# A change to a kernel

A Trainium2 kernel in raw Bass. Each change is traced through the code before it is run; then its result is given, and at the end why.

## The inputs

The reference program's inputs, by name, type and shape:

~~~text
x: float32 [16, 512, 128]
adj: float32 [512, 512]
L0_gnn_node_vec1: float32 [512, 10]
L0_gnn_node_vec2: float32 [10, 512]
L0_gnn_W: float32 [896, 128]
L0_gnn_b: float32 [128]
L1_gnn_W1: float32 [256, 128]
L1_gnn_b1: float32 [256]
L1_gnn_g1: float32 [256]
L1_gnn_be1: float32 [256]
L1_gnn_W2: float32 [128, 256]
L1_gnn_b2: float32 [128]
L1_gnn_g2: float32 [128]
L1_gnn_be2: float32 [128]
L2_gnn_Wg0: float32 [128, 128]
L2_gnn_bg0: float32 [128]
L2_gnn_Wg1: float32 [128, 128]
L2_gnn_bg1: float32 [128]
L2_gnn_Wih: float32 [4, 512, 128]
L2_gnn_Whh: float32 [4, 512, 128]
L2_gnn_bih: float32 [4, 512]
L2_gnn_bhh: float32 [4, 512]
L3_gnn_alpha_train: float32 [512]
L3_gnn_w: float32 [128, 128]
L3_gnn_d: float32 [128]
L3_gnn_fc_in_w: float32 [128, 128]
L3_gnn_fc_in_b: float32 [128]
~~~

## The kernel

This version passes the check below. Parts that the changes do not touch are left out, as marked.

~~~python
from contextlib import ExitStack
from math import comb
import concourse.bass as bass
from concourse import mybir
F32 = mybir.dt.float32
F32R = mybir.dt.float32r
ALU = mybir.AluOpType
ACT = mybir.ActivationFunctionType
AX_X = mybir.AxisListType.X
P = 128
B = 16
N = 512
D = 128
NT = N // P
# ... lines 15 to 17 left out
GB = 2
G = B // GB
# ... lines 20 to 26 left out
def need(eng, sem, value):
    if isinstance(value, int) and value <= 0:
        return
    eng.wait_ge(sem, value)
class Chain:
    def __init__(self, eng, sem):
        self.eng, self.sem, self.base, self.n = eng, sem, 0, 0
    def link(self, ins):
        self.n += 1
        ins.then_inc(self.sem, 1)
        self.eng.wait_ge(self.sem, self.base + self.n)
def f32(ap):
    return ap.bitcast(F32)
def program(nc, x_t, adj_n, adj_t, nv1_t, nv2, l0_w, l0_b, w1_t, bn1, w2_t, bn2, wg, bg0, bg1,
# ... lines 41 to 44 left out
    with ExitStack() as whole:
        def sem(name):
            return whole.enter_context(nc.semaphore(name))
        def sb(name, shape, dt=F32):
            return whole.enter_context(nc.sbuf_tensor(name, shape, dt))
        exponent = whole.enter_context(nc.sbuf_tensor("exponent", [P, 8], F32))
        banks = [whole.enter_context(nc.psum_tensor(f"bank{i}", [P, 512], F32)) for i in range(8)]
        ident = whole.enter_context(nc.sbuf_tensor("ident", [P, P], F32))
# ... lines 53 to 84 left out
    chain.link(nc.vector.scalar_tensor_tensor(out=mv[:, 1, :], in0=mv[:, 1, :], scalar=0.25, in1=mv[:, 1, :],
                                              op0=ALU.mult, op1=ALU.mult))
# ... lines 87 to 102 left out
def matmul3(pe, dst, lhs, rhs, start, stop, **kw):
    (lh, ll), (rh, rl) = lhs, rhs
    pe.matmul(dst, lh, rh, start=start, stop=False, **kw)
    pe.matmul(dst, lh, rl, start=False, stop=False, **kw)
    return pe.matmul(dst, ll, rh, start=False, stop=stop, **kw)
def first_half(nc, sem, banks, ident, exponent, scale2, shift2, x_t, adj_n, adj_t, nv1_t, nv2, l0_w, l0_b,
# ... lines 109 to 111 left out
    with ExitStack() as ctx:
        def sb(name, shape, dt=F32):
            return ctx.enter_context(nc.sbuf_tensor(name, shape, dt))
# ... lines 115 to 170 left out
        AGG = banks[6]
        ZB = [banks[6], banks[7]]
        block = ctx.enter_context(nc.Block())
        def tile(ap, i):
            return ap[:, i * P:(i + 1) * P]
# ... lines 176 to 261 left out
        def _(act):
# ... lines 263 to 286 left out
            def norm(b, par):
# ... lines 288 to 357 left out
        def _(dve):
# ... lines 359 to 375 left out
            for t in range(NT):
                ins = nc.vector.tensor_tensor(diag[:, t, :], tile(adjn[:, t, :], t), ident[:], ALU.mult)
# ... lines 378 to 395 left out
            def ahat():
                dve.wait_ge(pe_setup, 2)
                for t in range(NT):
                    ins = nc.vector.scalar_tensor_tensor(out=adjt[:, t, :], in0=adjt[:, t, :], scalar=dinv[:, t:t + 1],
# ... lines 400 to 406 left out
            def combine(b, par, first):
                for k in (1, 2, 3):
                    for t in (first, first + 1):
                        if k == 1:
                            dve.wait_ge(scaled, NT * b + t + 1)
                        ins = nc.vector.scalar_tensor_tensor(
# ... lines 413 to 496 left out
        def _(pe):
            pe.wait_ge(c_nv, 32)
            for t in range(NT):
                mm = pe.matmul(banks[t][:], tile(nv1s[:], t), nv2s[:], start=True, stop=True)
# ... lines 501 to 516 left out
            def slot(b, par, now, one, two):
# ... lines 518 to 520 left out
                if isinstance(b, int) and b == 0:
                    pe.wait_ge(dinv_spread, 1)
                    for t in range(NT):
                        mm = pe.matmul(tile(banks[7][:], t), ones[:], diag[:, t, :], start=True, stop=True)
                    mm.then_inc(pe_setup, 1)
# ... lines 526 to 532 left out
                if one:
                    if isinstance(b, int) and b == 1:
                        pe.wait_ge(weights_ready, 2)
                    pe.wait_ge(x1_lo, b)
                    need(pe, z_kept, HT * (b - 2) + 1)
                    for t in range(NT):
                        mm = matmul3(pe, AGG[:], (x1h[:, t, :], x1l[:, t, :]), (ahat_h[:, t, :], ahat_l[:, t, :]),
                                     t == 0, t == NT - 1)
                    mm.then_inc(agg_done, 1)
            phase_a(pe, slot)
            def second(b, par):
# ... lines 544 to 546 left out
                need(pe, o2_kept, b - 1)
                for h in range(HT):
                    mm = matmul3(pe, banks[par][:], (w2h[:, h, :], w2l[:, h, :]),
                                 (r_h[:, par, h, :], r_l[:, par, h, :]), h == 0, h == HT - 1)
                mm.then_inc(o2_done, 1)
            second(0, 0)
            second(1, 1)
            with pe.Fori(1, B // 2) as i:
# ... lines 555 to 561 stand in the diff
                x1_dram, o2_dram, x2_dram, out):
    with ExitStack() as ctx:
        def sb(name, shape, dt=F32):
            return ctx.enter_context(nc.sbuf_tensor(name, shape, dt))
        pow_h = sb("pow_h", [P, len(POWERS), NT, N], F32R)
        pow_l = sb("pow_l", [P, len(POWERS), NT, N], F32R)
        e_h, e_l = sb("e_h", [P, BABY, BABY, D], F32R), sb("e_l", [P, BABY, BABY, D], F32R)
# ... lines 569 to 572 left out
        ident_r = sb("ident_r", [P, P], F32R)
# ... lines 574 to 582 left out
        with ExitStack() as early:
            def scratch(name, shape, dt=F32):
                return early.enter_context(nc.sbuf_tensor(name, shape, dt))
            an, at = scratch("an", [P, NT, N]), scratch("at", [P, NT, N])
            nat_h, nat_l = scratch("nat_h", [P, NT, N], F32R), scratch("nat_l", [P, NT, N], F32R)
# ... lines 588 to 593 left out
            bp = scratch("bp", [P, KS, D])
            e = scratch("e", [P, BABY, BABY, D])
            bcols = scratch("bcols", [P, KS, KS])
            vec = scratch("vec", [P, NT, 3])
            vpad = scratch("vpad", [P, BABY, NT, KS])
            vpad_h, vpad_l = scratch("vpad_h", [P, BABY, NT, KS], F32R), scratch("vpad_l", [P, BABY, NT, KS], F32R)
            vec_t = scratch("vec_t", [KS, N])
            bc = scratch("bc", [KS, D])
        gate = [sb(f"gate{i}", [P, N]) for i in range(4)]
        cell = sb("cell", [P, N])
        st_h, st_l = sb("st_h", [P, N], F32R), sb("st_l", [P, N], F32R)
        x3 = sb("x3", [P, GB, NT, D])
# ... lines 606 to 626 stand in the diff
        x3_asked, x3_rooted, x3_shift = (s[k] for k in ("x3_asked", "x3_rooted", "x3_shift"))
        out_asked, out_rooted, out_shift = (s[k] for k in ("out_asked", "out_rooted", "out_shift"))
        x2_hi, x2_lo, h1_hi, h1_lo, gathered, gat_hi, gat_lo = (s[k] for k in ("x2_hi", "x2_lo", "h1_hi", "h1_lo", "gathered", "gat_hi", "gat_lo"))
        weighted, pre0_ready, pre1_ready, h_hi, h_ready = (s[k] for k in ("weighted", "pre0_ready", "pre1_ready", "h_hi", "h_ready"))
        gate_sum, gate_on, cell_ready, tanh_ready = (s[k] for k in ("gate_sum", "gate_on", "cell_ready", "tanh_ready"))
        state_hi, state_ready = s["state_hi"], s["state_ready"]
# ... lines 633 to 638 stand in the diff
        FB = banks[4:6]
        UB = banks[6:8]
        HB = [banks[GATE_BANK[1]], UB[0]]
        out_v = out.rearrange("b (t p) d -> b p t d", p=P)
        def tile(ap, i):
# ... lines 644 to 649 stand in the diff
            first = next(i for i, q in enumerate(PAIRS) if q[0] == p)
            return p, t, j, nw, (N if j is not None else GB * nw), sum(GATES[:c]), first
        def window(ap, c):
            p, t, j, nw, _, _, _ = shape_of(c)
            return ap[:, j, :] if j is not None else ap[:, :, t:p * (nw - 1) + t + 1:p]
# ... lines 655 to 676 stand in the diff
        def step(g, cell_step, pieces, fill, lstm, l3, front, done, const):
            def piece(name):
# ... lines 679 to 682 left out
                if kind in L3_NAMES:
                    if l3:
                        pieces[kind](g - 1, *i)
                elif kind in DONE_NAMES:
# ... lines 687 to 690 left out
            if isinstance(g, int) and g == -1:
                for name in START:
                    if name.startswith("const"):
                        const(int(name.split("_")[1]))
# ... lines 695 to 704 left out
        def run(eng, cell_step, pieces, const, fill, chain=None):
            step(-1, cell_step, pieces, fill, False, False, True, False, const)
            eng.wait_ge(constants_ready, 2)
# ... lines 708 to 723 left out
        def _(sp):
            def prep(g, j):
# ... lines 726 to 729 left out
            def norm(g, j):
# ... lines 731 to 733 left out
            def out_piece(g, j):
                sp.wait_ge(out_ready, GB * g + j + 1)
                sp.dma_start(out_v[GB * g + j], y[:, :, j, :]).then_inc(out_stored[j], 16)
            def last(g, lstm, l3, front):
# ... lines 738 to 744 left out
            def const(i):
# ... lines 746 to 754 left out
        def _(pool):
# ... lines 756 to 760 left out
            def norm(g, j):
# ... lines 762 to 764 left out
            def x3sum(g, j):
                root(x3_norm[j], x3_asked, x3_rooted, GB * g + j + 1)
            def x3split(g, j):
# ... lines 768 to 770 left out
            def last(g, lstm, l3, front):
                if lstm:
                    x3sum(g, 0)
            def outsum(g):
                root(out_norm, out_asked, out_rooted, g + 1)
            def const(i):
# ... lines 777 to 782 left out
        def _(act):
# ... lines 784 to 799 left out
            def prep(g, j):
# ... lines 801 to 803 left out
            def norm(g, j):
# ... lines 805 to 808 left out
                need(act, gathered, 2 * n)
                nc.scalar.copy(node_h[:], x2[:]).then_inc(x2_hi, 1)
            def gather(g, j, conv):
                act.wait_ge(gathered, 2 * (GB * g + j) + conv + 1)
                nc.scalar.copy(gat_h[:], FB[j][:]).then_inc(gat_hi, 1)
            def weight0(g, j):
                act.wait_ge(pre0_ready, GB * g + j + 1)
                nc.scalar.activation(flat(node_h[:]), pre[:, j, :], ACT.Relu).then_inc(h1_hi, 1)
            def x3norm(g, j):
                act.wait_ge(x3_shift, GB * g + j + 1)
                apply(x3_norm[j], [x3[:, j, t, :] for t in range(NT)]).then_inc(x3_ready, 1)
            def x3split(g, j):
                n = GB * g + j
                act.wait_ge(x3_ready, n + 1)
                need(act, power_done, BABY * n)
                nc.scalar.copy(x3h[:], x3[:, j, :, :]).then_inc(x3_hi, 1)
            def x3t(g, j):
                n = GB * g + j
                act.wait_ge(power_done, BABY * n + 1)
                need(act, coef_done, NT * n)
                nc.scalar.copy(th[:, 0, :], UB[j][:]).then_inc(power_hi, 1)
            def power(g, j, k):
# ... lines 831 to 840 stand in the diff
            def last(g, lstm, l3, front):
                if front:
# ... lines 843 to 847 left out
            def high(dst, first):
                for t in range(NT):
                    act.wait_ge(p_done, first + t + 1)
                    nc.scalar.copy(dst[:, t, :], banks[t][:]).then_inc(p_hi, 1)
            def const(i):
# ... lines 853 to 855 left out
                if i == 1:
                    act.wait_ge(a_ready, 1)
                    nc.scalar.copy(nat_h[:], an[:]).then_inc(nat_hi, 1)
                    nc.scalar.copy(pow_h[:, 0, :, :], at[:]).then_inc(a_hi, 1)
                if i == 2:
# ... lines 861 to 877 stand in the diff
            chain = Chain(dve, links)
            def cell_step(g, c):
                p, t, j, nw, n, before, first = shape_of(c)
                dve.wait_ge(gate_on, GATES_ALL * g + before + 2)
                if t == 0:
                    need(dve, tanh_ready, CELLS * g + c)
                    nc.vector.tensor_tensor(cell[:, 0:n], gate[0][:, 0:n], gate[2][:, 0:n], ALU.mult).then_inc(cell_ready, 1)
                else:
                    nc.vector.tensor_tensor(gate[0][:, 0:n], gate[0][:, 0:n], gate[2][:, 0:n], ALU.mult)
                    dve.wait_ge(gate_on, GATES_ALL * g + before + 3)
                    chain.link(nc.vector.tensor_tensor(gate[1][:, 0:n], gate[1][:, 0:n], cell[:, 0:n], ALU.mult))
                    nc.vector.tensor_tensor(cell[:, 0:n], gate[0][:, 0:n], gate[1][:, 0:n], ALU.add).then_inc(cell_ready, 1)
# ... lines 890 to 897 left out
                chain.link(nc.vector.tensor_tensor(whole_h, o, tc, ALU.mult))
                nc.vector.tensor_tensor(dst_l, whole_h, f32(dst_h), ALU.subtract).then_inc(state_ready, 1)
            def moments_of(norm, tiles, asked):
                for i, ap in enumerate(tiles):
# ... lines 902 to 904 left out
                nc.vector.tensor_tensor(norm.rstd[:], norm.mv[:, 1, :], norm.mv[:, 2, :], ALU.add).then_inc(asked, 1)
# ... lines 906 to 908 left out
            def turn(g, j):
# ... lines 910 to 913 left out
                nc.vector.tensor_tensor(flat(x2[:]), FB[j][:], flat(x1[:]), ALU.add).then_inc(x2_summed, 1)
                dve.wait_ge(x2_summed, n + 1)
                moments_of(x2_norm, [x2[:, t, :] for t in range(NT)], x2_asked)
            def norm(g, j):
                dve.wait_ge(x2_rooted, GB * g + j + 1)
                shift_of(x2_norm, x2_shift)
            def gather(g, j, conv):
                dve.wait_ge(gat_hi, 2 * (GB * g + j) + conv + 1)
                nc.vector.tensor_tensor(gat_l[:], FB[j][:], f32(gat_h[:]), ALU.subtract).then_inc(gat_lo, 1)
            def weight0(g, j):
# ... lines 924 to 926 left out
                nc.vector.tensor_tensor(pre[:, j, :], FB[j][:], flat(conv_bias[:]), ALU.add).then_inc(pre0_ready, 1)
                dve.wait_ge(h1_hi, n + 1)
                nc.vector.scalar_tensor_tensor(out=flat(node_l[:]), in0=pre[:, j, :], scalar=0.0, in1=f32(flat(node_h[:])),
                                               op0=ALU.max, op1=ALU.subtract).then_inc(h1_lo, 1)
            def weight1(g, j):
# ... lines 932 to 934 left out
                nc.vector.scalar_tensor_tensor(out=pre[:, j, :], in0=rows_bc[:], scalar=bg1s[:, 0:1], in1=FB[j][:],
                                               op0=ALU.mult, op1=ALU.add).then_inc(pre1_ready, 1)
            def x3sum(g, j):
                dve.wait_ge(x3_summed, GB * (g + 1))
                need(dve, x3_ready, GB * g + j + 1 - GB)
                moments_of(x3_norm[j], [x3[:, j, t, :] for t in range(NT)], x3_asked)
            def x3norm(g, j):
                dve.wait_ge(x3_rooted, GB * g + j + 1)
                shift_of(x3_norm[j], x3_shift)
            def x3t(g, j):
                n = GB * g + j
                dve.wait_ge(power_hi, BABY * n + 1)
                nc.vector.tensor_tensor(tl[:, 0, :], UB[j][:], f32(th[:, 0, :]), ALU.subtract).then_inc(power_lo, 1)
            def power(g, j, k):
                dve.wait_ge(power_hi, BABY * (GB * g + j) + k + 1)
                nc.vector.tensor_tensor(tl[:, k, :], UB[(j + k) % 2][:], f32(th[:, k, :]), ALU.subtract).then_inc(power_lo, 1)
            def coefs(g, j, half):
                n = GB * g + j
                need(dve, out_stored[j], 16 * g)
# ... lines 954 to 966 stand in the diff
                    shift_of(out_norm, out_shift)
            def last(g, lstm, l3, front):
                if front:
                    for j in range(GB):
                        dve.wait_ge(h_hi, GB * (g + 1) + j + 1)
                        nc.vector.scalar_tensor_tensor(out=hl[:, j, :], in0=pre[:, j, :], scalar=0.0, in1=f32(hh[:, j, :]),
                                                       op0=ALU.max, op1=ALU.subtract).then_inc(h_ready, 1)
                if lstm:
                    dve.wait_ge(x3_loaded, 16 * GB * (g + 1))
                    for j in range(GB):
                        dve.wait_ge(h_turned, GB * g + j + 1)
                        nc.vector.tensor_tensor(flat(x3[:, j, :, :]), HB[j][:], flat(x3[:, j, :, :]), ALU.add).then_inc(x3_summed, 1)
                    x3sum(g, 0)
            def outsum(g):
                dve.wait_ge(y_summed, 2 * (g + 1))
                need(dve, out_ready, GB * g)
                moments_of(out_norm, [y[:, t, j, :] for j in range(GB) for t in range(NT)], out_asked)
            own = Chain(dve, k_chain)
            def low(dst, hi, first):
                for t in range(NT):
                    dve.wait_ge(p_hi, first + t + 1)
                    nc.vector.tensor_tensor(dst[:, t, :], banks[t][:], f32(hi[:, t, :]), ALU.subtract).then_inc(p_lo, 1)
            def scale_f(k, bank, m):
                return nc.vector.tensor_scalar(e[:, k % BABY, k // BABY, :], tile(bank[:], m), float(comb(STEPS, k)), None, ALU.mult)
            def const(i):
# ... lines 992 to 1005 left out
                if i == 9:
                    dve.wait_ge(k_adj, 32)
                    for t in range(NT):
                        nc.vector.tensor_tensor(tile(an[:, t, :], t), tile(an[:, t, :], t), ident[:], ALU.subtract)
                        ins = nc.vector.tensor_tensor(tile(at[:, t, :], t), tile(at[:, t, :], t), ident[:], ALU.subtract)
                    own.link(ins)
                    for t in range(NT):
                        nc.vector.tensor_scalar(an[:, t, :], an[:, t, :], rates[:, t:t + 1], None, ALU.mult)
                        ins = nc.vector.tensor_tensor(at[:, t, :], at[:, t, :], banks[1][:], ALU.mult)
                    ins.then_inc(a_ready, 1)
                if i == 1:
                    dve.wait_ge(a_ready, 1)
                    nc.vector.memset(vec[:, :, 0], 1.0)
                    own.link(nc.vector.reduce_sum(vec[:, :, 1], an[:], AX_X))
                    dve.sem_inc(v_kept, 1)
                    dve.wait_ge(nat_hi, 1)
                    nc.vector.tensor_tensor(nat_l[:], an[:], f32(nat_h[:]), ALU.subtract)
                    dve.wait_ge(a_hi, 1)
                    nc.vector.tensor_tensor(pow_l[:, 0, :, :], at[:], f32(pow_h[:, 0, :, :]), ALU.subtract).then_inc(p_lo, 1)
                    for t in range(NT):
                        nc.vector.tensor_scalar(conv_bias[:, t, :], bg0s[:], row_sums[:, t:t + 1], None, ALU.mult)
                    own.link(nc.vector.tensor_scalar(bp[:, 1, :], ident[:], 1.0 - DT, None, ALU.mult))
                    dve.wait_ge(weff_done, 1)
                    nc.vector.scalar_tensor_tensor(out=bp[:, 1, :], in0=tile(banks[6][:], 0), scalar=DT, in1=bp[:, 1, :],
                                                   op0=ALU.mult, op1=ALU.add).then_inc(b_kept, 1)
                    dve.wait_ge(bcols_zero, 1)
                    for k in range(KS):
                        ins = nc.vector.tensor_scalar(bcols[:, k, k:k + 1], fcb[:], float(comb(STEPS, k)), None, ALU.mult)
                    own.link(ins)
                if i == 2:
                    low(pow_l[:, 1, :, :], pow_h[:, 1, :, :], 0)
                    dve.wait_ge(b_done, 1)
                    nc.vector.tensor_copy(bp[:, 2, :], tile(banks[6][:], 0)).then_inc(b_kept, 1)
                if i == 3:
                    dve.wait_ge(b_done, 2)
                    nc.vector.tensor_copy(bp[:, 3:5, :].rearrange("p k d -> p (k d)"), banks[7][:, 0:2 * D]).then_inc(b_kept, 1)
# ... lines 1042 to 1058 stand in the diff
                    ins.then_inc(f_kept, 1)
                    dve.wait_ge(f_done, 2)
                    for m in range(4):
# ... lines 1062 to 1064 left out
                    own.link(scale_f(0, banks[6], 0))
                if i == 6:
                    for j in range(STEPS):
                        for k in range(STEPS - j):
                            ek = e[:, k % BABY, k // BABY, :]
                            factor = DT * comb(j + k, k) + (1.0 if j == 0 and k == 0 else 0.0)
                            ins = nc.vector.scalar_tensor_tensor(out=ek, in0=bp[:, j, :], scalar=factor, in1=ek,
                                                                 op0=ALU.mult, op1=ALU.add)
# ... lines 1073 to 1079 stand in the diff
                    dve.wait_ge(bc_done, 1)
# ... lines 1081 to 1086 stand in the diff
            run(dve, cell_step, {"gather0": lambda g, j: gather(g, j, 0), "gather1": lambda g, j: gather(g, j, 1),
# ... lines 1088 to 1095 stand in the diff
                p, t, j, nw, n, before, first = shape_of(c)
                gates = [q for q in (0, 2, 1, 3) if t > 0 or q != 1]
                if j is not None:
# ... lines 1099 to 1101 left out
                need(pe, gate_on, GATES_ALL * g + before)
                if c == PAIRS.index((2, 1, None)):
                    need(pe, x3_summed, GB * g)
                for q in gates:
                    mm = matmul3(pe, flat_like(banks[GATE_BANK[q]], c), (tile(wih_h[:, p - 1, :], q), tile(wih_l[:, p - 1, :], q)),
                                 (window(hh, c), window(hl, c)), True, t == 0)
                    if t == 0:
                        mm.then_inc(gate_sum, 1)
# ... lines 1110 to 1119 left out
            def turn(g, j):
# ... lines 1121 to 1123 left out
                for t in range(NT):
                    mm = pe.transpose(tile(FB[j][:], t), tile(o2[:], t), ident[:])
                mm.then_inc(o2_turned, 1)
            def gather(g, j, conv):
# ... lines 1128 to 1132 left out
                for t in range(NT):
                    mm = matmul3(pe, FB[j][:], (node_h[:, t, :], node_l[:, t, :]), (adj_h[:, t, :], adj_l[:, t, :]),
                                 t == 0, t == NT - 1)
                mm.then_inc(gathered, 1)
            def weight0(g, j):
                pe.wait_ge(gat_lo, 2 * (GB * g + j) + 1)
                for t in range(NT):
                    mm = matmul3(pe, tile(FB[j][:], t), (tile(gat_h[:], t), tile(gat_l[:], t)),
                                 (wg_h[:, 0, :], wg_l[:, 0, :]), True, True)
                mm.then_inc(weighted, 1)
            def weight1(g, j):
                pe.wait_ge(gat_lo, 2 * (GB * g + j) + 2)
                matmul3(pe, FB[j][:], (wg_h[:, 1, :], wg_l[:, 1, :]), (gat_h[:], gat_l[:]), True, True).then_inc(weighted, 1)
            def x3t(g, j):
                n = GB * g + j
# ... lines 1148 to 1153 stand in the diff
                    mm = pe.transpose(tile(UB[j][:], t), x3[:, j, t, :], ident[:])
                mm.then_inc(power_done, 1)
# ... lines 1156 to 1163 stand in the diff
                    mm = matmul3(pe, UB[(j + k) % 2][:], (x3h[:, t, :], x3l[:, t, :]),
                                 (pow_h[:, k - 1, t, :], pow_l[:, k - 1, t, :]), t == 0, t == NT - 1)
                mm.then_inc(power_done, 1)
            def coefs(g, j, half):
                n = GB * g + j
                pe.wait_ge(power_lo, BABY * (n + 1))
                for t in (2 * half, 2 * half + 1):
                    if t >= 2:
                        pe.wait_ge(coef_lo, NT * n + t - 1)
                    for k in range(BABY):
                        mm = matmul3(pe, UB[t % 2][:, 0:3 * D], (tile(th[:, k, :], t), tile(tl[:, k, :], t)),
# ... lines 1175 to 1203 stand in the diff
                for t in range(NT):
                    for m in range(NT):
                        mm = matmul3(pe, banks[t][:], (tile(nat_h[:, m, :], t), tile(nat_l[:, m, :], t)),
                                     (pow_h[:, right, m, :], pow_l[:, right, m, :]), m == 0, m == NT - 1)
                    mm.then_inc(p_done, 1)
            def const(i):
                if i == 0:
                    pe.wait_ge(cols_ready, 1)
                    for v in range(2):
                        for t in range(NT):
                            mm = pe.matmul(tile(banks[v][:], t), ones2[:], diags[:, v, t, :], start=True, stop=True)
                        mm.then_inc(k_bc, 1)
                    pe.wait_ge(lws_ready, 1)
                    pe.matmul(tile(banks[6][:], 0), lws[:], lw[:], start=True, stop=True).then_inc(weff_done, 1)
                if i == 2:
                    pe.wait_ge(p_lo, 1)
                    product(0, 0)
                    pe.wait_ge(b_kept, 1)
                    pe.matmul(tile(banks[6][:], 0), bp[:, 1, :], bp[:, 1, :], start=True, stop=True).then_inc(b_done, 1)
                if i == 3:
                    pe.wait_ge(b_kept, 2)
                    pe.matmul(banks[7][:, 0:2 * D], bp[:, 2, :], bflat(1, 3), start=True, stop=True).then_inc(b_done, 1)
                    pe.wait_ge(v_kept, 1)
                    for t in range(NT):
                        for m in range(NT):
                            mm = pe.matmul(banks[6][:, t:t + 1], tile(at[:, m, :], t), vec[:, m, 1:2],
                                           start=(m == 0), stop=(m == NT - 1))
                    mm.then_inc(v2_done, 1)
                if i == 4:
                    pe.wait_ge(p_lo, 1 + NT)
                    product(1, NT)
# ... lines 1235 to 1272 stand in the diff
            run(pe, cell_step, {"gather0": lambda g, j: gather(g, j, 0), "gather1": lambda g, j: gather(g, j, 1),
# ... lines 1274 to 1280 stand in the diff
    import concourse.bacc as bacc
    from concourse.bass_utils import run_bass_kernel_spmd
# ... lines 1283 to 1323 left out
~~~

## The check

Each version is built for the chip and then run in the instruction-level simulator with its race detector on. The run must end, and the outputs must be finite and agree with the reference within bounds. A version can fail by a data race, a semaphore race, a deadlock, NaN or inf, wrong values, a read of memory that it has not written, or a refusal by the build. The simulator fills memory that was never written with NaN and refuses most reads of bytes that still belong to an earlier tile.

## Change 1, to the kernel above

~~~diff
--- before.py
+++ after.py
@@ -555,7 +555,7 @@
                 second(2 * i, 0)
                 second(2 * i + 1, 1)
 BABY = 3
-POWERS = [1, 2, 3, 6]
+POWERS = [1, 2, 3]
 KS = STEPS + 1
 def second_half(nc, sem, banks, ident, exponent, scale2, shift2, adj_n, adj_t, bg0, bg1, alpha, l3_w_t, l3_d,
                 fc_w, fc_b, adj_h, adj_l, wih_h, wih_l, whh_h, whh_l, wg_h, wg_l, gate_bias, row_sums,
@@ -606,21 +606,23 @@
         y = sb("y", [P, NT, GB, D])
         x3h, x3l = sb("x3h", [P, NT, D], F32R), sb("x3l", [P, NT, D], F32R)
         th, tl = sb("th", [P, BABY, N], F32R), sb("tl", [P, BABY, N], F32R)
-        gh, gl = sb("gh", [P, 2, NT, GB, D], F32R), sb("gl", [P, 2, NT, GB, D], F32R)
+        z1 = sb("z1", [P, NT, GB, D])
+        gh, gl = sb("gh", [P, NT, GB, D], F32R), sb("gl", [P, NT, GB, D], F32R)
+        vh, vl = sb("vh", [P, NT, GB, D], F32R), sb("vl", [P, NT, GB, D], F32R)
         k_adj, k_small = sem("k_adj"), sem("k_small")
         k_bc, k_alpha, cols_ready, lws_ready, bcols_zero, vpad_zero = (
             sem(k) for k in ("k_bc", "k_alpha", "cols_ready", "lws_ready", "bcols_zero", "vpad_zero"))
         weff_done, a_ready, nat_hi, a_hi, k_chain = (sem(k) for k in ("weff_done", "a_ready", "nat_hi", "a_hi", "k_chain"))
         p_done, p_hi, p_lo = sem("p_done"), sem("p_hi"), sem("p_lo")
         b_done, b_kept, v2_done, v_kept, f_done, f_kept = (sem(k) for k in ("b_done", "b_kept", "v2_done", "v_kept", "f_done", "f_kept"))
-        e_ready, e_hi, bc_done, vt_done, vt_kept, q_done, constants_ready = (
-            sem(k) for k in ("e_ready", "e_hi", "bc_done", "vt_done", "vt_kept", "q_done", "constants_ready"))
+        e_ready, e_hi, bc_done, vt_done, vt_kept, vt_turned, v5_kept, q_done, constants_ready = (
+            sem(k) for k in ("e_ready", "e_hi", "bc_done", "vt_done", "vt_kept", "vt_turned", "v5_kept", "q_done", "constants_ready"))
         s = {name: sem(name) for name in (
             "front_loaded", "normed2", "o2_turned", "x2_summed", "x2_asked", "x2_rooted", "x2_shift", "x2_ready", "x2_stored", "x2_hi", "x2_lo", "h1_hi", "h1_lo",
             "gathered", "gat_hi", "gat_lo", "weighted", "pre0_ready", "pre1_ready", "h_hi", "h_ready",
             "gate_sum", "gate_on", "cell_ready", "tanh_ready", "state_hi", "state_ready",
             "x3_loaded", "h_turned", "x3_summed", "x3_asked", "x3_rooted", "x3_shift", "x3_ready", "x3_hi", "x3_lo", "power_done", "power_hi", "power_lo",
-            "coef_done", "coef_hi", "coef_lo", "giant_done", "y_summed", "out_asked", "out_rooted", "out_shift", "out_ready", "links")}
+            "coef_done", "coef_hi", "coef_lo", "inner_done", "inner_summed", "inner_hi", "inner_lo", "giant_done", "y_summed", "out_asked", "out_rooted", "out_shift", "out_ready", "links")}
         front_loaded, normed2, o2_turned, x2_summed, x2_ready, x2_stored = (
             s[k] for k in ("front_loaded", "normed2", "o2_turned", "x2_summed", "x2_ready", "x2_stored"))
         x2_asked, x2_rooted, x2_shift = (s[k] for k in ("x2_asked", "x2_rooted", "x2_shift"))
@@ -633,6 +635,7 @@
         x3_loaded, h_turned, x3_summed, x3_ready, x3_hi, x3_lo = (
             s[k] for k in ("x3_loaded", "h_turned", "x3_summed", "x3_ready", "x3_hi", "x3_lo"))
         power_done, power_hi, power_lo, coef_done, coef_hi, coef_lo = (s[k] for k in ("power_done", "power_hi", "power_lo", "coef_done", "coef_hi", "coef_lo"))
+        inner_done, inner_summed, inner_hi, inner_lo = (s[k] for k in ("inner_done", "inner_summed", "inner_hi", "inner_lo"))
         giant_done, y_summed, out_ready, links = (s[k] for k in ("giant_done", "y_summed", "out_ready", "links"))
         out_stored = [sem(f"out_stored{j}") for j in range(GB)]
         GATE_BANK = {0: 0, 2: 1, 1: 2, 3: 3}
@@ -644,6 +647,8 @@
             return ap[:, i * P:(i + 1) * P]
         def flat(ap):
             return ap.rearrange("p t d -> p (t d)")
+        def halves(ap, half):
+            return ap[:, 2 * half:2 * half + 2, :, :].rearrange("p t j d -> p (t j d)")
         def shape_of(c):
             p, t, j = PAIRS[c]
             nw = N // p
@@ -655,22 +660,22 @@
         def flat_like(ap, c):
             _, _, j, nw, n, _, _ = shape_of(c)
             return ap[:, 0:n] if j is not None else ap[:, 0:n].rearrange("p (j w) -> p j w", j=GB)
-        FILL_PE = [["giant1b"], ["turn_0"], ["x3t_0", "power1_0"], ["gather0_0", "power2_0"], ["weight0_0", "coefs0_0"],
+        FILL_PE = [["giant0"], ["turn_0"], ["x3t_0", "power1_0"], ["gather0_0", "power2_0"], ["weight0_0", "coefs0_0"],
                    ["gather1_0", "coefs1_0", "turn_1"], ["x3t_1", "power1_1", "weight1_0"], ["power2_1", "gather0_1"],
-                   ["weight0_1", "coefs0_1"], ["gather1_1", "coefs1_1"], ["weight1_1", "giant0"]]
+                   ["weight0_1", "coefs0_1"], ["gather1_1", "coefs1_1"], ["weight1_1", "inner"]]
         FILL_ACT = [["prep_0"], ["x3norm_0", "x3split_0"], ["x3t_0", "norm_0", "power1_0"],
                     ["gather0_0", "power2_0", "out_0", "x3norm_1"], ["weight0_0", "coefs0_0", "prep_1", "x3split_1"],
                     ["gather1_0", "coefs1_0", "out_1"], ["x3t_1", "norm_1", "power1_1"], ["power2_1", "gather0_1"],
-                    ["weight0_1", "coefs0_1"], ["gather1_1", "coefs1_1"], []]
+                    ["weight0_1", "coefs0_1"], ["gather1_1", "coefs1_1"], ["inner"]]
         FILL_DVE = [["x3norm_0"], ["ysum", "turn_0"], ["norm_0", "x3t_0", "x3sum_1", "power1_0", "outsum"],
                     ["gather0_0", "power2_0", "out_0", "x3norm_1"], ["weight0_0", "coefs0_0"], ["gather1_0", "coefs1_0", "turn_1"],
                     ["norm_1", "x3t_1", "power1_1", "weight1_0"], ["power2_1", "gather0_1"], ["weight0_1", "coefs0_1"],
-                    ["gather1_1", "coefs1_1"], ["weight1_1", "giant0"]]
+                    ["gather1_1", "coefs1_1"], ["weight1_1", "inner"]]
         FILL_POOL = [[], ["x3split_0", "turn_0"], ["norm_0", "x3sum_1", "outsum"], [], ["x3split_1"], ["turn_1"], ["norm_1"],
                      [], [], [], []]
         FILL_SP = [["prep_0"], [], ["norm_0"], ["out_0", "prep_1"], [], ["out_1"], ["norm_1"], [], [], [], []]
-        L3_NAMES = ("x3sum", "x3norm", "x3split", "x3t", "power1", "power2", "coefs0", "coefs1", "giant0")
-        DONE_NAMES = ("giant1b", "ysum", "outsum", "out")
+        L3_NAMES = ("x3sum", "x3norm", "x3split", "x3t", "power1", "power2", "coefs0", "coefs1", "inner")
+        DONE_NAMES = ("giant0", "ysum", "outsum", "out")
         START = ["prep_0", "const_0", "turn_0", "norm_0", "const_9", "const_1", "gather0_0", "const_2", "weight0_0", "const_3",
                  "gather1_0", "const_4", "weight1_0", "prep_1", "turn_1", "norm_1", "const_5", "gather0_1", "const_6",
                  "weight0_1", "const_7", "gather1_1", "const_8", "weight1_1"]
@@ -831,10 +836,17 @@
                 act.wait_ge(power_done, BABY * (GB * g + j) + k + 1)
                 nc.scalar.copy(th[:, k, :], UB[(j + k) % 2][:]).then_inc(power_hi, 1)
             def coefs(g, j, half):
-                need(act, giant_done, 2 * g)
+                need(act, inner_done, 2 * g)
+                need(act, inner_lo, 2 * g)
                 for t in (2 * half, 2 * half + 1):
                     act.wait_ge(coef_done, NT * (GB * g + j) + t + 1)
-                    nc.scalar.copy(gh[:, :, t, j, :], UB[t % 2][:, D:3 * D].rearrange("p (k d) -> p k d", d=D)).then_inc(coef_hi, 1)
+                    nc.scalar.copy(z1[:, t, j, :], UB[t % 2][:, D:2 * D])
+                    nc.scalar.copy(gh[:, t, j, :], UB[t % 2][:, 2 * D:3 * D]).then_inc(coef_hi, 1)
+            def inner(g):
+                need(act, giant_done, 2 * g)
+                for half in range(2):
+                    act.wait_ge(inner_summed, 2 * g + half + 1)
+                    nc.scalar.copy(halves(vh, half), halves(z1, half)).then_inc(inner_hi, 1)
             def out_piece(g, j):
                 act.wait_ge(out_shift, g + 1)
                 apply(out_norm, [y[:, t, j, :] for t in range(NT)], j * NT).then_inc(out_ready, 1)
@@ -861,17 +873,13 @@
                     high(pow_h[:, 1, :, :], 0)
                 if i == 4:
                     high(pow_h[:, 2, :, :], NT)
-                if i == 5:
-                    high(nat_h, 2 * NT)
-                if i == 6:
-                    high(pow_h[:, 3, :, :], 3 * NT)
                 if i == 7:
                     act.wait_ge(e_ready, 1)
                     nc.scalar.copy(e_h[:], e[:]).then_inc(e_hi, 1)
             run(act, cell_step, {"gather0": lambda g, j: gather(g, j, 0), "gather1": lambda g, j: gather(g, j, 1),
                             "power1": lambda g, j: power(g, j, 1), "power2": lambda g, j: power(g, j, 2),
                             "coefs0": lambda g, j: coefs(g, j, 0), "coefs1": lambda g, j: coefs(g, j, 1),
-                            "prep": prep, "norm": norm, "weight0": weight0, "x3norm": x3norm, "x3split": x3split,
+                            "prep": prep, "norm": norm, "weight0": weight0, "x3norm": x3norm, "x3split": x3split, "inner": inner,
                             "x3t": x3t, "out": out_piece, "last": last}, const, FILL_ACT)
         @block.vector
         def _(dve):
@@ -954,13 +962,21 @@
                 for t in (2 * half, 2 * half + 1):
                     dve.wait_ge(coef_hi, NT * n + t + 1)
                     nc.vector.tensor_tensor(y[:, t, j, :], UB[t % 2][:, 0:D], euler_bias[:, t, :], ALU.add)
-                    nc.vector.tensor_tensor(gl[:, :, t, j, :], UB[t % 2][:, D:3 * D].rearrange("p (k d) -> p k d", d=D),
-                                            f32(gh[:, :, t, j, :]), ALU.subtract).then_inc(coef_lo, 1)
-            def giant(g, half):
+                    nc.vector.tensor_tensor(gl[:, t, j, :], UB[t % 2][:, 2 * D:3 * D], f32(gh[:, t, j, :]),
+                                            ALU.subtract).then_inc(coef_lo, 1)
+            def inner(g):
                 dve.wait_ge(coef_lo, NT * GB * (g + 1))
-                dve.wait_ge(giant_done, 2 * g + half + 1)
-                part = y[:, 2 * half:2 * half + 2, :, :].rearrange("p t j d -> p (t j d)")
-                nc.vector.tensor_tensor(part, part, UB[half][:], ALU.add).then_inc(y_summed, 1)
+                for half in range(2):
+                    dve.wait_ge(inner_done, 2 * g + half + 1)
+                    nc.vector.tensor_tensor(halves(z1, half), halves(z1, half), UB[half][:], ALU.add).then_inc(inner_summed, 1)
+                for half in range(2):
+                    dve.wait_ge(inner_hi, 2 * g + half + 1)
+                    nc.vector.tensor_tensor(halves(vl, half), halves(z1, half), f32(halves(vh, half)),
+                                            ALU.subtract).then_inc(inner_lo, 1)
+            def ysum(g):
+                for i, half in enumerate((1, 0)):
+                    dve.wait_ge(giant_done, 2 * g + i + 1)
+                    nc.vector.tensor_tensor(halves(y, half), halves(y, half), UB[half][:], ALU.add).then_inc(y_summed, 1)
             def out_piece(g, j):
                 if j == 0:
                     dve.wait_ge(out_rooted, g + 1)
@@ -1042,17 +1058,18 @@
                     dve.wait_ge(v2_done, 1)
                     own.link(nc.vector.tensor_copy(vec[:, :, 2], banks[6][:, 0:NT]))
                     dve.wait_ge(vpad_zero, 1)
-                    for q in range(BABY):
+                    for q in range(BABY - 1):
                         ins = nc.vector.tensor_copy(vpad[:, q, :, BABY * q:BABY * (q + 1)], vec[:])
                     own.link(ins)
-                    own.link(nc.vector.tensor_copy(vpad_h[:], vpad[:]))
-                    nc.vector.tensor_tensor(vpad_l[:], vpad[:], f32(vpad_h[:]), ALU.subtract).then_inc(v_kept, 1)
+                    first_two = slice(0, BABY - 1)
+                    own.link(nc.vector.tensor_copy(vpad_h[:, first_two], vpad[:, first_two]))
+                    nc.vector.tensor_tensor(vpad_l[:, first_two], vpad[:, first_two], f32(vpad_h[:, first_two]),
+                                            ALU.subtract).then_inc(v_kept, 1)
                 if i == 4:
                     low(pow_l[:, 2, :, :], pow_h[:, 2, :, :], NT)
                     dve.wait_ge(b_done, 3)
                     nc.vector.tensor_copy(bp[:, 5:9, :].rearrange("p k d -> p (k d)"), banks[7][:]).then_inc(b_kept, 1)
                 if i == 5:
-                    low(nat_l, nat_h, 2 * NT)
                     dve.wait_ge(f_done, 1)
                     for m in range(4):
                         ins = scale_f(STEPS - m, banks[6], m)
@@ -1073,7 +1090,6 @@
                         if j < STEPS - 1:
                             own.link(ins)
                     ins.then_inc(e_ready, 1)
-                    low(pow_l[:, 3, :, :], pow_h[:, 3, :, :], 3 * NT)
                 if i == 7:
                     dve.wait_ge(e_hi, 1)
                     nc.vector.tensor_tensor(e_l[:], e[:], f32(e_h[:]), ALU.subtract)
@@ -1081,6 +1097,14 @@
                     nc.vector.tensor_copy(bc[:], banks[7][0:KS, 0:D])
                     dve.wait_ge(vt_done, 1)
                     nc.vector.tensor_copy(vec_t[:], banks[6][0:KS, :]).then_inc(vt_kept, 1)
+                    dve.wait_ge(vt_turned, 1)
+                    turned = banks[7][:].rearrange("p (t n) -> p t n", n=P)[:, :, BABY:2 * BABY]
+                    own.link(nc.vector.tensor_copy(vpad[:, 2, :, 2 * BABY:KS], turned))
+                    own.link(nc.vector.tensor_copy(vpad_h[:, 2], vpad[:, 2]))
+                    nc.vector.tensor_tensor(vpad_l[:, 2], vpad[:, 2], f32(vpad_h[:, 2]), ALU.subtract).then_inc(v5_kept, 1)
+                    dve.wait_ge(vt_done, 2)
+                    dve.wait_ge(vt_kept, 1)
+                    nc.vector.tensor_tensor(vec_t[:], vec_t[:], banks[6][0:KS, :], ALU.add).then_inc(vt_kept, 1)
                 if i == 8:
                     dve.wait_ge(q_done, 1)
                     nc.vector.tensor_copy(euler_bias[:].rearrange("p t d -> p (t d)"), banks[7][:]).then_inc(constants_ready, 2)
@@ -1088,8 +1112,7 @@
                             "power1": lambda g, j: power(g, j, 1), "power2": lambda g, j: power(g, j, 2),
                             "coefs0": lambda g, j: coefs(g, j, 0), "coefs1": lambda g, j: coefs(g, j, 1),
                             "turn": turn, "norm": norm, "weight0": weight0, "weight1": weight1, "x3sum": x3sum,
-                            "x3norm": x3norm, "x3t": x3t, "giant0": lambda g: giant(g, 0),
-                            "ysum": lambda g: giant(g, 1), "outsum": outsum, "out": out_piece, "last": last}, const, FILL_DVE, chain)
+                            "x3norm": x3norm, "x3t": x3t, "inner": inner, "ysum": ysum, "outsum": outsum, "out": out_piece, "last": last}, const, FILL_DVE, chain)
         @block.tensor
         def _(pe):
             def cell_step(g, c):
@@ -1148,6 +1171,7 @@
                 pe.wait_ge(x3_ready, n + 1)
                 if j == 0:
                     pe.wait_ge(x3_summed, GB * (g + 1))
+                    need(pe, y_summed, 2 * g)
                 else:
                     pe.wait_ge(coef_lo, NT * n)
                 for t in range(NT):
@@ -1156,8 +1180,6 @@
             def power(g, j, k):
                 n = GB * g + j
                 pe.wait_ge(x3_lo, n + 1)
-                if k == 1 and j == 0:
-                    need(pe, y_summed, 2 * g)
                 if k > 1:
                     pe.wait_ge(power_lo, BABY * n + k - 1)
                 for t in range(NT):
@@ -1175,29 +1197,33 @@
                                      (e_h[:, k, :, :].rearrange("p a d -> p (a d)"), e_l[:, k, :, :].rearrange("p a d -> p (a d)")),
                                      k == 0, k == BABY - 1)
                     mm.then_inc(coef_done, 1)
-            def giant(g, half, parts=(0, 1)):
+            def by_cube(half, high, low):
+                for t in (2 * half, 2 * half + 1):
+                    for m in range(NT):
+                        mm = matmul3(pe, UB[half][:, (t % 2) * GB * D:(t % 2 + 1) * GB * D],
+                                     (tile(pow_h[:, 2, m, :], t), tile(pow_l[:, 2, m, :], t)),
+                                     (high[:, m, :, :].rearrange("p j d -> p (j d)"), low[:, m, :, :].rearrange("p j d -> p (j d)")),
+                                     m == 0, m == NT - 1)
+                return mm
+            def inner(g):
                 pe.wait_ge(coef_lo, NT * GB * (g + 1))
-                for t in (2 * half + part for part in parts):
-                    dst = UB[half][:, (t % 2) * GB * D:(t % 2 + 1) * GB * D]
-                    for k in range(2):
-                        for m in range(NT):
-                            mm = matmul3(pe, dst, (tile(pow_h[:, 2 + k, m, :], t), tile(pow_l[:, 2 + k, m, :], t)),
-                                         (gh[:, k, m, :, :].rearrange("p j d -> p (j d)"), gl[:, k, m, :, :].rearrange("p j d -> p (j d)")),
-                                         k == 0 and m == 0, k == 1 and m == NT - 1)
-                if parts[-1] == 1:
-                    mm.then_inc(giant_done, 1)
+                for half in range(2):
+                    by_cube(half, gh, gl).then_inc(inner_done, 1)
+            def giant(g, half):
+                pe.wait_ge(inner_lo, 2 * (g + 1))
+                by_cube(half, vh, vl).then_inc(giant_done, 1)
             def last(g, lstm, l3, front):
                 if lstm:
                     pe.wait_ge(state_ready, CELLS * (g + 1))
                     for j in range(GB):
                         if j == 1 and l3:
-                            pe.wait_ge(y_summed, 2 * g - 1)
+                            pe.wait_ge(inner_summed, 2 * g)
                         for t in range(NT):
                             pe.matmul(tile(HB[j][:], t), tile(hh[:, j, :], t), ident_r[:], start=True, stop=False)
                             mm = pe.matmul(tile(HB[j][:], t), tile(hl[:, j, :], t), ident_r[:], start=False, stop=True)
                         mm.then_inc(h_turned, 1)
                 if l3:
-                    giant(g - 1, 1, (0,))
+                    giant(g - 1, 1)
             def bflat(a, b):
                 return bp[:, a:b, :].rearrange("p k d -> p (k d)")
             def product(right, first):
@@ -1235,38 +1261,37 @@
                     pe.wait_ge(b_kept, 3)
                     pe.matmul(banks[7][:], bp[:, 4, :], bflat(1, 5), start=True, stop=True).then_inc(b_done, 1)
                 if i == 5:
-                    pe.wait_ge(p_lo, 1 + 2 * NT)
-                    for t in range(NT):
-                        for m in range(NT):
-                            pe.matmul(tile(banks[t][:], m), tile(pow_h[:, 2, m, :], t), ident_r[:], start=True, stop=False)
-                            mm = pe.matmul(tile(banks[t][:], m), tile(pow_l[:, 2, m, :], t), ident_r[:], start=False, stop=True)
-                        mm.then_inc(p_done, 1)
                     pe.wait_ge(v_kept, 2)
                     pe.matmul(banks[6][:], fcw[:], bflat(0, 4), start=True, stop=True).then_inc(f_done, 1)
                     pe.wait_ge(b_kept, 4)
                     pe.matmul(banks[7][:], fcw[:], bflat(4, 8), start=True, stop=True).then_inc(f_done, 1)
                     pe.wait_ge(f_kept, 1)
                     pe.matmul(banks[6][:, 0:D], fcw[:], bflat(8, 9), start=True, stop=True).then_inc(f_done, 1)
-                if i == 6:
-                    pe.wait_ge(p_lo, 1 + 3 * NT)
-                    product(2, 3 * NT)
                 if i == 7:
                     pe.wait_ge(f_kept, 2)
                     for k in range(KS):
                         mm = pe.matmul(banks[7][0:KS, 0:D], bcols[:, k, :], bp[:, STEPS - k, :], start=(k == 0), stop=(k == KS - 1))
                     mm.then_inc(bc_done, 1)
-                    pe.wait_ge(p_lo, 1 + 4 * NT)
-                    for q in (2, 1):
-                        for m in range(NT):
-                            matmul3(pe, banks[6][0:KS, :], (vpad_h[:, q, m, :], vpad_l[:, q, m, :]),
-                                    (pow_h[:, 1 + q, m, :], pow_l[:, 1 + q, m, :]), q == 2 and m == 0, False, skip_group_check=True)
+                    pe.wait_ge(p_lo, 1 + 2 * NT)
+                    for m in range(NT):
+                        matmul3(pe, banks[6][0:KS, :], (vpad_h[:, 1, m, :], vpad_l[:, 1, m, :]),
+                                (pow_h[:, 2, m, :], pow_l[:, 2, m, :]), m == 0, False, skip_group_check=True)
                     for m in range(NT):
                         pe.matmul(tile(banks[6][0:KS, :], m), vpad_h[:, 0, m, :], ident_r[:], start=False, stop=False, skip_group_check=True)
                         mm = pe.matmul(tile(banks[6][0:KS, :], m), vpad_l[:, 0, m, :], ident_r[:], start=False, stop=(m == NT - 1),
                                        skip_group_check=True)
                     mm.then_inc(vt_done, 1)
+                    pe.wait_ge(vt_kept, 1)
+                    for t in range(NT):
+                        mm = pe.matmul(banks[7][:, t * P:t * P + KS], tile(vec_t[:], t), ident[0:KS, 0:KS], start=True, stop=True)
+                    mm.then_inc(vt_turned, 1)
+                    pe.wait_ge(v5_kept, 1)
+                    for m in range(NT):
+                        mm = matmul3(pe, banks[6][0:KS, :], (vpad_h[:, 2, m, :], vpad_l[:, 2, m, :]),
+                                     (pow_h[:, 2, m, :], pow_l[:, 2, m, :]), m == 0, m == NT - 1)
+                    mm.then_inc(vt_done, 1)
                 if i == 8:
-                    pe.wait_ge(vt_kept, 1)
+                    pe.wait_ge(vt_kept, 2)
                     for t in range(NT):
                         mm = pe.matmul(tile(banks[7][:], t), tile(vec_t[:], t), bc[:], start=True, stop=True)
                     mm.then_inc(q_done, 1)
@@ -1274,7 +1299,7 @@
                             "power1": lambda g, j: power(g, j, 1), "power2": lambda g, j: power(g, j, 2),
                             "coefs0": lambda g, j: coefs(g, j, 0), "coefs1": lambda g, j: coefs(g, j, 1),
                             "turn": turn, "weight0": weight0, "weight1": weight1, "x3t": x3t,
-                            "giant0": lambda g: giant(g, 0), "giant1b": lambda g: giant(g, 1, (1,)),
+                            "inner": inner, "giant0": lambda g: giant(g, 0),
                             "last": last}, const, FILL_PE)
 def kernel(**inputs):
     import numpy as np
~~~

### Trace

1. Hunks in order.
- `POWERS` drops 6; `pow_h`/`pow_l` shrink to 3 slots.
- New `z1`, `vh`, `vl`; `gh`/`gl` lose the k axis; six new semaphores.
- `halves` helper; fill lists: PE `giant0` first, `inner` last; ACT and DVE gain `inner`.
- ACT `coefs` writes `z1`, `gh`; ACT `inner` writes `vh`; ACT consts 5, 6 removed.
- DVE `coefs`, `inner`, `ysum`; const 3 splits `vpad[0:2]` only; `low` calls removed; const 7 builds `vpad[:, 2]` from `banks[7]` and adds into `vec_t`.
- PE: `y_summed` wait moves to `x3t`; `by_cube`, `inner`, `giant`; `last` waits `inner_summed`; const 5 transposes and const 6 removed; const 7 gains two stages; const 8 waits `vt_kept` 2.

2. Space and maths. Removed: 2×8 KiB of powers, 2×4 KiB of `gh`/`gl`; added 3×4 KiB. Net 12 KiB less. The sum becomes y0 + M3(z1 + M3 z2), replacing M3 z1 + M6 z2, with the same `lhsT` slices of slot 2. Equal.

3. Order in the loop. L3 pieces run with group g-1 in step g; `last(g)` runs `giant(g-1, 1)`; the DONE pieces belong to the following step (their index line is left out; `giant1b` paired the same way). So `giant_done` for group n: 2n+1 from half 1, 2n+2 from half 0. `ysum` iterates `(1, 0)` with waits 2n+1, 2n+2: n=0 gives 1, 2; n=7 gives 15, 16. Matches. The Trainium skill, "PSUM — Partial Sum Buffer", states that matmuls start and complete in program order, so each count names one half.

4. Banks UB[0], UB[1] for group n.
- PE `inner` waits `coef_lo` 8(n+1): DVE has read the last coefs, after ACT's `coef_hi`.
- `last`, j=1 writes HB[1]=UB[0] after `inner_summed` 2g = 2(n+1): both halves of `inner` read.
- `giant(n,1)` writes UB[1] after `inner_lo` 2(n+1), which follows `inner_summed` through `inner_hi`.
- `giant0` writes UB[0]: has DVE `last` read HB[1]? DVE `last` precedes the next step's cell work; PE `giant0` follows cell_step 0, whose waits are partly left out. `need(pe, x3_summed, GB * g)` is printed only for pair (2,1,None). Is that c=0? With 11 fill slots and `shape_of`, PAIRS is not printed. `giant(g, half)` itself waits only `inner_lo`, raised by DVE before its `last`. This stays open on unseen lines; cell_step(g,0) also does `need(pe, gate_on, GATES_ALL * g + before)`, which covers ACT only of the previous step, and the left-out lines 1099 to 1101 must wait `h_ready`, raised before the `x3_summed` adds.

5. That suspicion, followed. Before the change, UB[0] was first rewritten in a step by `x3t_0`, after `pe.wait_ge(x3_summed, GB * (g + 1))`; `giant1b` wrote only UB[1]. Now `giant0` writes UB[0] in slot 0, earlier. DVE `last` order: `hl` writes (`h_ready`), then `tensor_tensor(flat(x3...), HB[j][:], ...)` with `x3_summed`. The read of HB[1] at j=1 raises `x3_summed` to 2(g+1). What PE knows before `giant0` in step g+1: `h_ready`, `state_ready`, `inner_lo`, `gate_on`, all raised before that read, unless c=0 is (2,1,None). A pair with t=1 needs the state of (2,0,None) first, since DVE `cell_step` with t>0 reads `cell` from the previous step of the chain; so it cannot be first. `before`=0 at c=0, so `gate_on` is the old step's total. Its purpose is also clear: t=1 is the first use of `GATE_BANK[1]`=bank 2=HB[0].
If fill slot 0 ran after the whole of cell_step 0, could PE wait on DVE cell work of the new step? For t=0 the printed path ends with `mm.then_inc(gate_sum, 1)`; no `state_ready` wait is printed on it. Pair 0 must have t=0. So no printed wait ties `giant0` to DVE's read of HB[1].

6. First trip with numbers. `giant0` for n=0 runs in step 2. Step 1 `last`: PE writes HB[1], `h_turned`=4, then `giant(0,1)` on UB[1]. DVE waits `x3_loaded` 64, `h_turned` 4, reads UB[0], `x3_summed`=4. PE goes on: step 2 cell 0, then `giant(0,0)`: `inner_lo` ≥ 2, already met; `by_cube` writes `UB[0][:, 0:256]` with start. The pair PE-write / DVE-read of bank 6 has no semaphore edge. An indirect edge through ACT? `gate_on` at 2·GATES_ALL comes from ACT's step 1 cells, earlier than `last`. ACT `x3norm_0` would carry it, but it sits in slot 1 and PE waits on `x3_ready` only in slot 2. The same page states that two engines on one bank and quadrant must be semaphore-guarded. In time DVE likely reads first (24 matmuls of `giant` intervene), so values may be right, but the access is unordered.

7. Remaining loop places.
- `x3t` j=0 waits `y_summed` 2g: both halves of group g-1 read before UB[0]; `power1_0` on UB[1] follows on PE. DVE `ysum` is slot 1 and PE `giant0` slot 0: no cycle.
- ACT `inner` waits `giant_done` 2n before `vh`; `giant0(n-1)` ran in slot 0. `vl` follows through `inner_hi`.
- `z1`: ACT rewrite after `inner_lo` 2n; `gh` after `inner_done` 2n; DVE `inner` reads after `coef_lo`, which follows `coef_hi`, attached only to the later ACT copy.
- `y` in `ysum`: written by DVE `coefs`, covered by `coef_lo` wait in `inner`.

8. Constants. `p_lo` now ends at 1+2·4=9; PE waits 9. The removed const-5 wait `p_lo` 9 guarded banks 0 to 3, no longer written there. `vt_kept` 1 covers both DVE reads (banks 7, 6) before PE overwrites bank 7; `v5_kept` follows the read of `turned`; bank 6 rewrite follows `vt_kept`. `turned` columns 3:6 of t·128 lie inside written 0:9 (KS=9 from `bp[:, 5:9]`); `vpad[:, 2]` other columns come from the `vpad_zero` memset, left out. DVE bank 7 read of `turned` is finished before const 8 (`vt_kept` 2). Matmul with 9 partitions fp32, moving 9 columns: plain fp32, like the `bc` matmul. M3·(M3 v) equals the old M6 v. Banks 0 to 3: ACT/DVE reads of product(1) are ordered before the loop by PE's wait 9.

9. Weighing. No deadlock, space or value fault was found. The one open access is `giant0` writing UB[0] against DVE `last` reading HB[1], with the only `x3_summed` waits coming later on PE. It is unordered on every schedule unless a left-out wait in cell_step 0 covers it. The race detector is expected to report it in step 2.

Verdict before the run: it fails with a data race (chance of passing: 22 in 100).

### Result

The version failed with a data race.

~~~text
PsumBankConflict: PSUM bank conflict (core 0): PE WRITE(bank6) and the earlier DVE READ(bank6) both use PSUM bank 6, partitions 0-31, and nothing orders them: the earlier instruction is DVE instruction #955 and engine PE is only synchronized with DVE instructions through #952.
Prior Instruction I-3778 : DVE TensorTensor wait:S[h_turned]>=4 out=[dt.float32@x3_set+512:[[1024, 128], [1, 512]]] in=[dt.float32@bank6_set:[[512, 128], [1, 512]], dt.float32@x3_set+512:[[1024, 128], [1, 512]]] op=AluOpType.add  update:S[x3_summed]++1
Current Instruction I-5914 :  PE Matmult wait:S[inner_lo]>=R[PE_tmp_5911] out=[dt.float32@bank6_set:[[512, 128], [1, 256]]] in=[dt.float32r@vh_set:[[1024, 128], [1, 256]], dt.float32r@pow_h_set+4096:[[6144, 128], [1, 128]]] start_tensor_calc=True stop_tensor_calc=False tile_size=(128, 128) tile_position=(0, 0) 
~~~

## Trying a fix

Steps 5 and 6 found this. The prior instruction is DVE `last`'s add for `j` 1 (`h_turned` 4, raising `x3_summed` to 4); the current one is `giant0`'s first bank 6 write, with only `inner_lo` waited for. PE `last`, where `lstm` is known, must wait for that `x3_summed` count.

~~~diff
--- before.py
+++ after.py
@@ -1225,4 +1225,6 @@
                 if l3:
                     giant(g - 1, 1)
+                    if lstm:
+                        pe.wait_ge(x3_summed, GB * (g + 1))
             def bflat(a, b):
                 return bp[:, a:b, :].rearrange("p k d -> p (k d)")
~~~

For g=1 the new wait asks for 4, the count raised by the add in the message, so the next `giant0` follows the bank 6 read. PE has raised `h_turned` already, so no cycle shows; the DMA behind `x3_loaded` rests on left-out lines. Without `lstm` there is no add and no wait, so the tail asks for no unreachable count. A second fault hidden in the new pieces is the main risk, but the recount found none. Chance of passing: 85 in 100.

The patched version passed the check.

The run confirms that the wait at the end of PE `last` orders `giant0`'s write of bank 6 after the DVE read; the patched version was not run on a chip. This cures the fault with somewhat more order than needed: PE now also holds the next step's first cell work, which touches no bank 6, until DVE's add is done. That overlap is given up; nothing of the change is undone.

## Why change 1 failed

The rule comes from the Trainium skill, "PSUM — Partial Sum Buffer": two engines on one bank and quadrant must be kept apart by a semaphore.

In the original kernel that slot held `giant1b`, which wrote `UB[1]`; the next write of `UB[0]` was `x3t`, behind `pe.wait_ge(x3_summed, GB * (g + 1))`.

A chip is exposed too (not run): if DVE is late, for instance on `x3_loaded`, it reads overwritten data, or, by that page, collides with a hardware error and wrong reads.

The trace in hindsight. Steps 5 and 6 decided it and hold. Two points rested on left-out lines: that PE `cell_step` waits `h_ready` (step 4), and that it has no `state_ready` wait for pair 0 (step 5). The step index of the DONE pieces (step 3) was inferred. The message settles the open doubt: no left-out wait covers the read. Step 7 noted the `z1` copy without its own increment; the later ACT copy's increment stands for it, and the patched version keeps this unchanged and passes, which settles nothing about the chip.

To carry over. When a change moves a matmul to another slot or to another PSUM bank, find the last accesses of that bank by other engines, under every name that the bank has (`HB[1]` is `UB[0]`). Then check that waits, direct or through a third engine, order those accesses before the new write, not only before the write that used to come first.
